# A change to a kernel

A Trainium2 kernel in raw Bass. Each change is traced through the code before it is run; then its result is given, and at the end why.

## The inputs

The reference program's inputs, by name, type and shape:

~~~text
x: float32 [8, 128, 128]
cond_1024: float32 [8, 128]
fside_Bx1x1024x16_0: float32 [8, 1, 128, 16]
L0_cond_router_W: float32 [256, 8]
L0_cond_router_bias: float32 [8]
L0_cond_w1: float32 [128, 256]
L0_cond_w3: float32 [128, 256]
L0_cond_w2: float32 [256, 128]
L0_cond_W1e: float32 [8, 128, 128]
L0_cond_W2e: float32 [8, 128, 128]
L0_ffn_router_w: float32 [8, 128]
L0_ffn_w1: float32 [128, 1536]
L0_ffn_w2: float32 [1536, 128]
L1_cond_W_z: float32 [128, 128]
L1_cond_U_z: float32 [128, 128]
L1_cond_C_z: float32 [128, 128]
L1_cond_b_z: float32 [128]
L1_cond_W_r: float32 [128, 128]
L1_cond_U_r: float32 [128, 128]
L1_cond_C_r: float32 [128, 128]
L1_cond_b_r: float32 [128]
L1_cond_W: float32 [128, 128]
L1_cond_U: float32 [128, 128]
L1_cond_C: float32 [128, 128]
L1_cond_b: float32 [128]
L1_ffn_W1: float32 [8, 128, 512]
L1_ffn_b1: float32 [8, 512]
L1_ffn_W2: float32 [8, 512, 128]
L1_ffn_b2: float32 [8, 128]
L1_ffn_gate_w: float32 [128, 8]
L1_ffn_gate_b: float32 [8]
L1_ffn_temperature: float32 []
L2_cond_W: float32 [128, 128]
L2_cond_fc_bias: float32 [128]
L2_ffn_gate_w: float32 [128, 8]
L2_ffn_gate_b: float32 [8]
L2_ffn_w1: float32 [8, 128, 512]
L2_ffn_b1: float32 [8, 512]
L2_ffn_w2: float32 [8, 512, 128]
L2_ffn_b2: float32 [8, 128]
L3_cond_Wx: float32 [128, 128]
L3_cond_Wh: float32 [128, 128]
L3_cond_b: float32 [128]
L3_ffn_P_w: float32 [64, 128]
L3_ffn_U1: float32 [12, 64]
L3_ffn_U2: float32 [12, 64]
L3_ffn_U3: float32 [12, 64]
L3_ffn_W1: float32 [12, 512, 128]
L3_ffn_W2: float32 [12, 128, 512]
L3_ffn_b2: float32 [12, 128]
~~~

## The kernel

This version passes the check below. Parts that the changes do not touch are left out, as marked.

~~~python
from contextlib import ExitStack
import concourse.bass as bass
from concourse import mybir
F32 = mybir.dt.float32
F32R = mybir.dt.float32r
ALU = mybir.AluOpType
ACT = mybir.ActivationFunctionType
AX = mybir.AxisListType
P = 128
B, T, D = 8, 128, 128
CT = 32
CHUNKS = T // CT
N = CT * B
TILES = N // P
E = 8
E3 = 12
NR3 = 3
F = 512
Q = F // P
R = 16
DA = 64
LU = E * Q // 2
# ... lines 23 to 30 left out
HOLD = 4
MID_SLOT = 7
GRU_SLOT = L0_UNITS.index(("F", 5, 0)) + 5
def layer_units(stream, k, first=0, last=LU):
    return [(stream, i, k) for i in range(first, last)]
UNITS = L0_UNITS[:-HOLD] + layer_units("A", 0) + L0_UNITS[-HOLD:]
# ... lines 37 to 40 left out
SLOTS = len(UNITS) + 2
AT = {u: n for n, u in enumerate(UNITS)}
A_START = AT["A", 0, 0]
C3 = AT["A", 0, CHUNKS - 1]
UP_HI_SLOTS = [8 + e for e in range(E)], [A_START + 4 + 2 * e for e in range(E)]
W1_SLOTS = [AT[stream, i, k] for k in (1, 2) for stream, i in zip("AAABBB", (7, 9, 11, 7, 9, 11))]
def unit(n):
    return UNITS[n] if 0 <= n < len(UNITS) else ("", 0, 0)
def fills_y(u):
    return u[0] in "CF" and u[:2] != ("C", 0) or u[0] in "AB" and u[1] % 2 == 1
DOWNS = [n for n, u in enumerate(UNITS) if fills_y(u)]
def gru_steps(n):
    if n >= A_START:
        return [n - A_START + CT] if n - A_START < (CHUNKS - 1) * CT else []
    return []
def beat(n, quarter):
    g = 4 * (n - GRU_SLOT) + quarter
    if not GRU_SLOT <= n < A_START or g // 3 >= CT or g % 3 == 2:
        return None, None
    return (g // 3, None) if g % 3 == 0 else (None, g // 3)
def rnn_steps(n):
    return [2 * (n - C3), 2 * (n - C3) + 1] if C3 <= n < C3 + CT else []
L3_ADDR, L3_SCORE, L3_DW, W2_SLOT = [C3 + CT // 2 + i for i in (0, 1, 9, 6)]
POOL_FIRST = [0, 1, 2, 4]
AHEAD = [C3 + CT - 4 + 2 * j for j in range(3)]
def x_early(n):
    stream, i, k = unit(n)
    return [("logits0", k)] if (stream, i) == ("A", 0) else [("logits1", k)] if (stream, i) == ("B", 0) else []
def x_mid(n):
    names = [(name, unit(n - lag)[2]) for name, lag, place in (
        ("c", 4, ("C", 5)), ("f", 4, ("F", 5)), ("logits", 5, ("C", 5)), ("sum0", 3, ("A", LU - 1)),
        ("sum1", 3, ("B", LU - 1)), ("w0", 6, ("A", 0)), ("w1", 6, ("B", 0))) if unit(n - lag)[:2] == place]
    return names
def x_late(n):
    names = [("mid", m) for m in range(3) if n == MID_SLOT]
    names += [("zp", unit(n - 3)[2])] if unit(n - 3)[:2] == ("A", LU - 1) else []
    names += [(name, 0) for name, slot in (("addr", L3_ADDR), ("score", L3_SCORE), ("dw", L3_DW)) if slot == n]
    names += [("down", n - W2_SLOT)] if 0 <= n - W2_SLOT < E3 else []
    return names
X = []
for n in range(SLOTS):
    X += x_early(n) + x_mid(n) + x_late(n)
X += [("sum1", CHUNKS - 1)]
M_PRO, M_L3 = 2, 4
U_X, Y_L3 = 2, 2 * E3 // 4
def m_of(*name):
    return M_PRO + X.index(name)
U0_L3 = U_X + len(UNITS)
Y0_L3 = len(DOWNS)
M0_L3 = M_PRO + len(X)
def routed(l, k):
    return 2 * k + l + 1 + ((l, k) == (1, CHUNKS - 1))
def at(start, n):
    return slice(start, start + n)
def made_by_act(n):
    return sum(stream in "FAB" or stream == "C" and i > 1 for stream, i, c in UNITS[:n + 1])
class OwnOrder:
    def __init__(self, engine, sem):
        self.engine, self.sem, self.n = engine, sem, 0
    def __call__(self, instruction):
        instruction.then_inc(self.sem, 1)
        self.n += 1
        self.engine.wait_ge(self.sem, self.n)
def adaln_ffn_program(nc, a, out):
    with ExitStack() as ctx:
        def sb(name, shape, dtype=F32, scope=ctx):
            return scope.enter_context(nc.sbuf_tensor(name, shape, dtype))
        def parts(name, shape):
            return sb(name + "_hi", shape, F32R), sb(name + "_lo", shape, F32R)
        def psum(name):
            return ctx.enter_context(nc.psum_tensor(name, [P, 512], F32))
        def sem(name):
            return ctx.enter_context(nc.semaphore(name))
        ident = sb("ident", [P, P])
# ... lines 115 to 158 left out
        NG = TILES * NR3 * E3
        l3_cmp_a = sb("l3_cmp_a", [P, NG * E3])
        with ExitStack() as raw:
            stage = sb("stage", [P, E3 * F], scope=raw)
            l3_up_turned = sb("l3_up_turned", [P, E3, F], scope=raw)
# ... lines 164 to 172 left out
        scaled[1] = sb("scaled_lo", [P, E3, N], F32R)
        hid3[1] = sb("hid3_lo", [P, 2, 512], F32R)
        with ExitStack() as layers:
            with ExitStack() as raw:
                l1_up_raw = sb("l1_up_raw", [P, E, F], scope=raw)
            l1_up_lo = sb("l1_up_lo", [P, E, F], F32R, scope=layers)
            l1_up_hi = sb("l1_up_hi", [P, E, F], F32R, scope=layers)
            l1_dn = sb("l1_dn", [P, E, Q, D], scope=layers)
        with ExitStack() as raw:
            w2_raw = sb("w2_raw", [P, E3 * F], scope=raw)
        l3_dn_lo = sb("l3_dn_lo", [P, E3, Q, D], F32R)
        l3_dn = (sb("l3_dn_hi", [P, E3, Q, D], F32R), l3_dn_lo)
        with ExitStack() as early:
            l0_up = sb("l0_up", [P, E, P], scope=early)
            l0_dn = sb("l0_dn", [P, E, D], scope=early)
            l0_w13 = sb("l0_w13", [P, 2, 2 * P], scope=early)
            l0_w2 = sb("l0_w2", [P, 2, D], scope=early)
            silu = sb("silu", [P, 512], scope=early)
            act = sb("act", [P, 512], scope=early)
            gru_c = sb("gru_c", [P, 3 * D], scope=early)
            relu = sb("relu", [P, 2, 512], scope=early)
# ... lines 194 to 235 left out
        pair_w = sb("pair_w", [P, 4 * D], F32R)
        U = [psum("U0"), psum("U1")]
        Y = [psum("Y0"), psum("Y1")]
        M = [psum("M0"), psum("M1")]
        ZR = psum("ZR")
        HH = psum("HH")
        consts = sem("consts")
        ld_first, ld_l0f = sem("ld_first"), sem("ld_l0f")
        ld_x, ld_small, ld_l0, ld_gru = sem("ld_x"), sem("ld_small"), sem("ld_l0"), sem("ld_gru")
        ld_l1, ld_l2, ld_w1, ld_w2 = sem("ld_l1"), sem("ld_l2"), sem("ld_w1"), sem("ld_w2")
        u_full, u_free = sem("u_full"), sem("u_free")
        y_full, y_free = sem("y_full"), sem("y_free")
        m_full, m_free = sem("m_full"), sem("m_free")
        e_full, ga_full, gd_full = sem("e_full"), sem("ga_full"), sem("gd_full")
        l3_hid = sem("l3_hid")
        set_up = sem("set_up")
        l0_sig, silu_done = sem("l0_sig"), sem("silu_done")
        gru_zr, gru_gates, gru_rh = sem("gru_zr"), sem("gru_gates"), sem("gru_rh")
        gru_hh, gru_cand, gru_h, gru_keep = sem("gru_hh"), sem("gru_cand"), sem("gru_h"), sem("gru_keep")
        l1_split, z_scaled, pre_full, l2_gelu = sem("l1_split"), sem("z_scaled"), sem("pre_full"), sem("l2_gelu")
        up_hi, up_split = sem("up_hi"), sem("up_split")
        w1_turned, w1_hi, w1_split, w2_hi = sem("w1_turned"), sem("w1_hi"), sem("w1_split"), sem("w2_hi")
        zeros, scaled_odd = sem("zeros"), sem("scaled_odd")
        soft_gap, soft_tanh, comb_ready = sem("soft_gap"), sem("soft_tanh"), sem("comb_ready")
        b_full, b_free = sem("b_full"), sem("b_free")
        scaled_hi, scaled_all = sem("scaled_hi"), sem("scaled_all")
        l3_hid_hi, l3_hid_all = sem("l3_hid_hi"), sem("l3_hid_all")
        relu_done = sem("relu_done")
        rnn_pre, rnn_h = sem("rnn_pre"), sem("rnn_h")
        l3_consts, l3_ready, out_done = sem("l3_consts"), sem("l3_ready"), sem("out_done")
        dve_own, pool_own = sem("dve_own"), sem("pool_own")
        L0_LOADS, L0F_LOADS, GRU_LOADS, L12_LOADS, W1_LOADS = 5, 2, 6, 2, 4
        first_loads = [
            (cond[:, :], a["cond_1024"]),
            (rows[:, 0:E], a["L0_cond_router_bias"].unsqueeze(0)),
            (rows[:, E:2 * E], a["L1_ffn_gate_b"].unsqueeze(0)),
            (rows[:, 2 * E:3 * E], a["L2_ffn_gate_b"].unsqueeze(0)),
            (rows[:, 3 * E:], a["L1_ffn_temperature"].unsqueeze(0)),
            (l0_rw[:, :, :], a["L0_cond_router_W"].rearrange("(h d) e -> d h e", h=2)),
            (l0f_rw_in[:, :], a["L0_ffn_router_w"]),
        ]
# ... lines 277 to 303 left out
        FIRST, SMALL = len(first_loads), len(small_loads)
        def broadcast_bank(c, j):
            return HH if c == 0 and j < len(AHEAD) else (HH, U[1])[j % 2]
        def low_of(j):
            return (scaled_all, POOL_FIRST.index(j) + 1) if j in POOL_FIRST else (scaled_odd, (j - 1) // 2)
        def bank_of(*name):
            return M[m_of(*name) % 2]
        block = ctx.enter_context(nc.Block())
        @block.sync
        def _(sp):
            sp.dma_start(x_in, a["x"].rearrange("b t d -> t b d")).then_inc(ld_x, 16)
            sp.dma_start(l0_w13[:, 0, :], a["L0_cond_w1"]).then_inc(ld_l0, 16)
            sp.dma_start(l0_w13[:, 1, :], a["L0_cond_w3"]).then_inc(ld_l0, 16)
            for dst, src in first_loads:
                sp.dma_start(dst, src).then_inc(ld_first, 16)
            sp.dma_start(l0_up[:, :, :], a["L0_cond_W1e"].rearrange("e c h -> c e h")).then_inc(ld_l0, 16)
            sp.dma_start(l0_w2[:, :, :], a["L0_cond_w2"].rearrange("(q p) d -> p q d", p=P)).then_inc(ld_l0, 16)
            sp.dma_start(l0_dn[:, :, :], a["L0_cond_W2e"].rearrange("e h c -> h e c")).then_inc(ld_l0, 16)
            sp.dma_start(l0f_up[:, :], a["L0_ffn_w1"]).then_inc(ld_l0f, 16)
            sp.dma_start(l0f_dn[:, :, :], a["L0_ffn_w2"].rearrange("(q p) d -> p q d", p=P)).then_inc(ld_l0f, 16)
            sp.dma_start(l1_up_raw[:, :, :], a["L1_ffn_W1"].rearrange("e d f -> d e f")).then_inc(ld_l1, 16)
            sp.dma_start(l1_dn[:, :, :, :], a["L1_ffn_W2"].rearrange("e (q p) d -> p e q d", p=P)).then_inc(ld_l1, 16)
            sp.dma_start(l2_up_raw[:, :, :], a["L2_ffn_w1"].rearrange("e d f -> d e f")).then_inc(ld_l2, 16)
            sp.dma_start(l2_dn[:, :, :, :], a["L2_ffn_w2"].rearrange("e (q p) d -> p e q d", p=P)).then_inc(ld_l2, 16)
            for b in range(W1_LOADS):
                sp.dma_start(stage[at(b * 32, 32), :].rearrange("p (j d) -> p j d", d=32),
                             a["L3_ffn_W1"].rearrange("e (j p) d -> p (e j) d", p=32)[:, :, at(b * 32, 32)]).then_inc(ld_w1, 16)
            sp.wait_ge(u_full, U_X + AT["A", LU - 1, CHUNKS - 1] + 1)
            sp.dma_start(w2_raw[:, :].rearrange("o (e h) -> o e h", e=E3),
                         a["L3_ffn_W2"].rearrange("e o h -> o e h")).then_inc(ld_w2, 16)
            for c in range(CHUNKS):
                for i in range(TILES):
                    sp.wait_ge(y_free, Y0_L3 + c * Y_L3 + (i + 1) * E3 // 4)
                    for b in range(P // CT):
                        sp.dma_start(out[i * (P // CT) + b, c * CT:(c + 1) * CT, :],
                                     acc_a[b * CT:(b + 1) * CT, i, :]).then_inc(out_done, 16)
            sp.wait_ge(out_done, CHUNKS * B * 16)
        @block.gpsimd
        def _(pool):
# ... lines 343 to 369 left out
            def gru_keep_of(step):
                h = h_gru[:, at((step - 1) % (2 * CT) * B, B)]
                if step:
                    pool.wait_ge(gru_h, step)
                pool.wait_ge(gru_gates, 2 * step + 2)
                own(nc.gpsimd.tensor_scalar(zh[:, :], zr_s[:, 0, :], -0.5, 0.5, ALU.mult, ALU.add))
                nc.gpsimd.tensor_tensor(out=keep[:, :], in0=zh[:, :], in1=h, op=ALU.mult).then_inc(gru_keep, 1)
# ... lines 377 to 386 left out
            def scaled_low(c, j):
                pool.wait_ge(scaled_hi, c * (E3 // 2) + j + 1)
                source = weighted if c else l3_weighted
                nc.gpsimd.tensor_tensor(out=scaled[1][:, 2 * j:2 * j + 2, :].rearrange("p e n -> p (e n)"),
                                        in0=source[:, j % 2, :],
                                        in1=scaled[0][:, 2 * j:2 * j + 2, :].rearrange("p e n -> p (e n)"),
                                        op=ALU.subtract).then_inc(scaled_all, 1)
            def hidden_low(c, half):
                pool.wait_ge(l3_hid_hi, 2 * c + half + 1)
                nc.gpsimd.tensor_tensor(out=hid3[1][:, half, :], in0=gated[:, half, :], in1=hid3[0][:, half, :],
                                        op=ALU.subtract).then_inc(l3_hid_all, 1)
# ... lines 398 to 407 left out
        def _(sc):
# ... lines 409 to 416 left out
            def gru_gates_of(step):
                sc.wait_ge(gru_zr, 2 * step + 1)
                nc.scalar.activation(zr_s[:, 1, :], HH[:, at(step % CT * B, B)], ACT.Tanh, scale=0.5).then_inc(gru_gates, 1)
                sc.wait_ge(gru_zr, 2 * step + 2)
                nc.scalar.activation(zr_s[:, 0, :], ZR[:, at(step % CT * B, B)], ACT.Tanh, scale=0.5).then_inc(gru_gates, 1)
            def gru_cand_of(step):
                sc.wait_ge(gru_hh, step + 1)
                nc.scalar.activation(cand[:, :], HH[:, at(N + step % CT * B, B)], ACT.Tanh).then_inc(gru_cand, 1)
            def rnn_step(step):
                sc.wait_ge(rnn_pre, step + 1)
                nc.scalar.activation(h3[:, at((step + 1) * B, B)], ZR[:, at(step % CT * B, B)], ACT.Tanh,
                                     bias=rnn_b[:, 0:1]).then_inc(rnn_h, 1)
# ... lines 429 to 445 left out
            def square_l0(n):
                stream, i, k = unit(n)
                if stream == "F":
                    sc.wait_ge(relu_done, k * 6 + i + 1)
                    nc.scalar.activation(gated[:, n % 4, :], relu[:, i % 2, :], ACT.Square).then_inc(ga_full, 1)
            def sigmoid_l0(n):
                if unit(n - 5)[:2] == ("C", 5):
                    sc.wait_ge(m_free, m_of("logits", unit(n - 5)[2]) + 1)
                    nc.scalar.activation(sig_a[:, 0:TILES * E], score[:, 0:TILES * E], ACT.Sigmoid).then_inc(l0_sig, 1)
            def softmax_tanh(count, n, r=R12):
                sc.wait_ge(soft_gap, count)
                nc.scalar.activation(r[1][:, 0:n], r[5][:, 0:n], ACT.Tanh, scale=0.5).then_inc(soft_tanh, 1)
            def routing(n):
                for l, stream in enumerate("AB"):
                    if unit(n - 1)[:2] == (stream, 0):
                        softmax_tanh(routed(l, unit(n - 1)[2]), TILES * E)
                if n == L3_SCORE + 2:
                    softmax_tanh(2 * CHUNKS, TILES * NR3 * E3, R3)
            def l2_input(n):
                if unit(n - 4)[:2] == ("A", LU - 1):
                    k = unit(n - 4)[2]
                    sc.wait_ge(pre_full, k + 1)
                    nc.scalar.activation(l2_in[:, :], bank_of("zp", k)[:, 0:N], ACT.Gelu).then_inc(l2_gelu, 1)
            def up_high(n):
                for l in range(2):
                    if n not in UP_HI_SLOTS[l]:
                        continue
                    e = UP_HI_SLOTS[l].index(n)
                    if e == 0:
                        sc.wait_ge((ld_l1, ld_l2)[l], 16 * L12_LOADS)
                        if l == 1:
                            sc.wait_ge(y_full, DOWNS.index(AT["C", 5, CHUNKS - 1]) + 1)
                    nc.scalar.activation(up[l][0][:, e, :], (l1_up_raw, l2_up_raw)[l][:, e, :], ACT.Copy).then_inc(up_hi, 1)
            def scaled_first_high(j):
                sc.wait_ge(b_free, j + 1)
                nc.scalar.activation(scaled[0][:, 2 * j:2 * j + 2, :].rearrange("p e n -> p (e n)"), l3_weighted[:, j % 2, :],
                                     ACT.Copy).then_inc(scaled_hi, 1)
            def l3_high(n):
                if n - 1 in AHEAD:
                    scaled_first_high(AHEAD.index(n - 1))
                if n in W1_SLOTS:
                    e = W1_SLOTS.index(n)
                    sc.wait_ge(w1_turned, e + 1)
                    nc.scalar.activation(l3_up[0][:, e, :], l3_up_turned[:, e, :], ACT.Copy).then_inc(w1_hi, 1)
                if 0 <= n - W2_SLOT < E3:
                    e = n - W2_SLOT
                    sc.wait_ge(m_full, m_of("down", e) + 1)
                    nc.scalar.activation(l3_dn[0][:, e, :, :].rearrange("p q d -> p (q d)"), bank_of("down", e)[:, :],
                                         ACT.Copy).then_inc(w2_hi, 1)
            for n in range(A_START):
                for quarter in range(4):
                    gates, cand_step = beat(n, quarter)
                    if gates is not None:
                        gru_gates_of(gates)
                    if cand_step is not None:
                        gru_cand_of(cand_step)
                    if quarter == 2:
                        hidden(n)
# ... lines 504 to 525 left out
            def idle(*_):
                pass
# ... lines 528 to 545 left out
        def _(dve):
            own = OwnOrder(dve, dve_own)
            v = nc.vector
            def tt(out, in0, in1, op):
                return v.tensor_tensor(out=out, in0=in0, in1=in1, op=op)
            def ts(out, in0, s1, op0, s2=None, op1=None):
                if op1 is None:
                    return v.tensor_scalar(out, in0, s1, None, op0)
                return v.tensor_scalar(out, in0, s1, s2, op0, op1)
            def stt(out, in0, scalar, in1, op0, op1):
                return v.scalar_tensor_tensor(out=out, in0=in0, scalar=scalar, in1=in1, op0=op0, op1=op1)
            def grp(t, g, n):
                return t[:, 0:g * n].rearrange("p (g n) -> p g n", g=g)
            def over(t, g, n):
                return t[:, 0:g].unsqueeze(2).to_broadcast([P, g, n])
            def by_tile(bank):
                return bank[:, 0:TILES * D].rearrange("p (i d) -> p i d", i=TILES)
            def rank_compare(scores, g, n, room, parts=range(3)):
                s = grp(scores, g, n)
                ca, cb = [t[:, 0:g * n * n].rearrange("p (g a b) -> p g a b", g=g, a=n) for t in room]
                other = s.unsqueeze(2).to_broadcast([P, g, n, n])
                mine = s.unsqueeze(3).to_broadcast([P, g, n, n])
                earlier = earlier8 if n == E else earlier12
                if 0 in parts:
                    own(tt(ca, other, mine, ALU.is_gt))
                if 1 in parts:
                    own(tt(cb, other, mine, ALU.is_equal))
                if 2 in parts:
                    own(tt(cb, cb, earlier[:, :, :].unsqueeze(1).to_broadcast([P, g, n, n]), ALU.mult))
            def rank_mask_top(g, n, k, room, r=R12, parts=range(2)):
                score, sig_a, sig_b, rank, mask, gap, top, den = r
                ca, cb = [t[:, 0:g * n * n].rearrange("p (g a b) -> p g a b", g=g, a=n) for t in room]
                if 0 in parts:
                    own(tt(ca, ca, cb, ALU.add))
                if 1 in parts:
                    own(v.tensor_reduce(out=grp(rank, g, n), in_=ca, axis=AX.X, op=ALU.add))
                    own(ts(mask[:, 0:g * n], rank[:, 0:g * n], k - 0.5, ALU.is_lt))
            def top_mask(scores, g, n, k, room):
                rank_compare(scores, g, n, room)
                rank_mask_top(g, n, k, room)
            def softmax_gaps(g, n, r=R12):
                score, sig_a, sig_b, rank, mask, gap, top, den = r
                own(v.tensor_reduce(out=top[:, 0:g], in_=grp(score, g, n), axis=AX.X, op=ALU.max))
                tt(grp(gap, g, n), grp(score, g, n), over(top, g, n), ALU.subtract).then_inc(soft_gap, 1)
            def softmax_terms(count, g, n, r=R12):
                m = g * n
                score, sig_a, sig_b, rank, mask, gap, top, den = r
                dve.wait_ge(soft_tanh, count)
                own(ts(sig_b[:, 0:m], sig_a[:, 0:m], -1.0, ALU.mult, 1.0, ALU.add))
                own(v.reciprocal(sig_b[:, 0:m], sig_b[:, 0:m]))
                own(stt(sig_a[:, 0:m], sig_a[:, 0:m], 1.0, sig_b[:, 0:m], ALU.add, ALU.mult))
# ... lines 597 to 609 left out
            def h_of(step):
                return h_gru[:, at(step % (2 * CT) * B, B)]
            def gru_reset(step):
                h = h_of(step - 1)
                dve.wait_ge(gru_gates, 2 * step + 1)
                if step:
                    dve.wait_ge(gru_h, step)
                stt(rh[:, :], zr_s[:, 1, :], 1.0, h, ALU.add, ALU.mult).then_inc(gru_rh, 1)
            def gru_update(step):
                dve.wait_ge(gru_cand, step + 1)
                dve.wait_ge(gru_keep, step + 1)
                own(stt(fresh[:, :], zr_s[:, 0, :], 1.0, cand[:, :], ALU.add, ALU.mult))
                stt(h_of(step), fresh[:, :], 0.5, keep[:, :], ALU.mult, ALU.add).then_inc(gru_h, 1)
            def split_l1(step):
                if step % CT not in (CT // 2 + 4, CT - 1):
                    return
                half = step % CT == CT - 1
                if half:
                    dve.wait_ge(gru_h, step + 1)
                src = h_gru[:, at(step // CT % 2 * N + half * (N // 2), N // 2)]
                cols = at(half * (N // 2), N // 2)
                own(v.tensor_copy(l1_x[0][:, cols], src))
                tt(l1_x[1][:, cols], src, l1_x[0][:, cols], ALU.subtract).then_inc(l1_split, 1)
# ... lines 633 to 645 left out
            GX = T * B // P
            SX = GX * E
# ... lines 648 to 678 left out
            S = TILES * E
            def f_router_compare(k):
                dve.wait_ge(l0_sig, k + 1)
                rank_compare(sig_a, TILES, E, (cmp_a, cmp_b))
            def f_router_weights(k):
                comb_b = comb_f[k % 2]
                own(tt(comb_b[:, :], sig_a[:, 0:S], mask[:, 0:S], ALU.mult))
                own(v.tensor_reduce(out=den[:, 0:TILES], in_=grp(comb_b, TILES, E), axis=AX.X, op=ALU.add))
                own(ts(den[:, 0:TILES], den[:, 0:TILES], 1e-20, ALU.add))
                own(v.reciprocal(den[:, 0:TILES], den[:, 0:TILES]))
                own(tt(grp(comb_b, TILES, E), grp(comb_b, TILES, E), over(den, TILES, E), ALU.mult))
            PAIR = [((i * 2 + e2) * D, e2, i) for e2 in range(2) for i in range(TILES)]
            def finish(n):
                stream, i, k = unit(n)
                if (stream, i) == ("C", 0):
                    dve.wait_ge(e_full, k + 1)
                    stt(silu[:, :], act[:, :], 1.0, U[n % 2][:, :], ALU.add, ALU.mult).then_inc(silu_done, 1)
                if (stream, i) == ("C", 1):
                    dve.wait_ge(u_full, U_X + n + 1)
                    dve.wait_ge(silu_done, k + 1)
                    stt(gated[:, n % 4, :], silu[:, :], 0.5, U[n % 2][:, :], ALU.mult, ALU.mult).then_inc(gd_full, 1)
# ... lines 700 to 716 left out
            def taken(*name):
                dve.wait_ge(m_full, m_of(*name) + 1)
                return bank_of(*name)
            def later_set_up():
# ... lines 721 to 725 left out
                own(tt(pair_bias[:, 3 * D:], pair_bias[:, 3 * D:], cond_pair[:, :], ALU.add))
                dve.wait_ge(m_free, m_of("mid", 1) + 1)
                dve.wait_ge(zeros, 7)
                own(v.tensor_copy(pair_w[0:40, :], pair_bias[:, :]))
# ... lines 730 to 733 left out
                v.tensor_copy(l3_uT[:, :], m[0:DA, 256:256 + NR3 * E3]).then_inc(m_free, 1)
                dve.wait_ge(ld_gru, 16 * GRU_LOADS)
                ts(gru_u[:, 2, :], gru_u[:, 2, :], 0.5, ALU.mult).then_inc(set_up, 1)
            def take_sums(n):
                if n == MID_SLOT + 1:
                    later_set_up()
                stream, i, k = unit(n - 4)
                if (stream, i) == ("C", 5):
                    ts(c0[k % 2][:, :], taken("c", k)[:, 0:N], 1.0 / 3.0, ALU.mult).then_inc(m_free, 1)
                if (stream, i) == ("F", 5):
                    tt(x1[:, at(k * N, N)], xT[:, at(k * N, N)], taken("f", k)[:, 0:N], ALU.add).then_inc(m_free, 1)
                stream, i, k = unit(n - 5)
                if (stream, i) == ("C", 5):
                    v.tensor_copy(score[:, 0:S], taken("logits", k)[:, 0:S]).then_inc(m_free, 1)
            def up_low(n):
                for l in range(2):
                    if n - 1 in UP_HI_SLOTS[l]:
                        e = UP_HI_SLOTS[l].index(n - 1)
                        dve.wait_ge(up_hi, l * E + e + 1)
                        tt(up[l][1][:, e, :], (l1_up_raw, l2_up_raw)[l][:, e, :], up[l][0][:, e, :],
                           ALU.subtract).then_inc(up_split, 1)
            def turn_w1(n):
                if n in W1_SLOTS:
                    e = W1_SLOTS.index(n)
                    if e == 0:
                        dve.wait_ge(ld_w1, 16 * W1_LOADS)
                    v.transpose(l3_up_turned[:, e, :], stage[:, at(e * F, F)]).then_inc(w1_turned, 1)
                if n - 2 in W1_SLOTS:
                    e = W1_SLOTS.index(n - 2)
                    dve.wait_ge(w1_hi, e + 1)
                    tt(l3_up[1][:, e, :], l3_up_turned[:, e, :], l3_up[0][:, e, :], ALU.subtract).then_inc(w1_split, 1)
            def route_f(n):
                for back in (6, 7, 8):
                    stream, i, k = unit(n - back)
                    if (stream, i) == ("C", 5):
                        if back == 6:
                            f_router_compare(k + 1)
                        elif back == 7:
                            rank_mask_top(TILES, E, 2, (cmp_a, cmp_b))
                        else:
                            f_router_weights(k)
            def add_layer(n):
                stream, i, k = unit(n)
                if stream and stream in "AB" and i % 2 == 1:
                    j, e = DOWNS.index(n), i // 2
                    acc, comb_l = ((acc_a, comb_a), (acc_b, comb_b))[stream == "B"]
                    if e == 0:
                        dve.wait_ge(comb_ready, routed(int(stream == "B"), k))
                    for part in range(TILES):
                        add_expert(j, [(t * D, t, t, e) for t in range(TILES)], part, acc, comb_l, e == 0)
            def routing_scores(l, k):
                bank = taken(f"logits{l}", k)
                tt(grp(score, TILES, E), grp(bank, TILES, E),
                   bc[:, (1 + l) * E:(2 + l) * E].unsqueeze(1).to_broadcast([P, TILES, E]), ALU.add).then_inc(m_free, 1)
                dve.wait_ge(m_free, m_of(f"logits{l}", k) + 1)
                if l == 0:
                    own(ts(score[:, 0:S], score[:, 0:S], inv_temp[:, 0:1], ALU.mult))
                softmax_gaps(TILES, E)
            def layer_sums(n):
# ... lines 793 to 798 left out
                if (stream, i) == ("B", LU - 1):
                    tt(x3[:, at(k * N, N)], x1[:, at(k * N, N)], taken("sum1", k)[:, 0:N], ALU.add).then_inc(m_free, 1)
                stream, i, k = unit(n - 4)
                if (stream, i) == ("A", LU - 1):
# ... lines 803 to 823 left out
            def l3_gather(c):
                dve.wait_ge(rnn_h, (c + 1) * CT)
                v.tensor_copy(l3_in.rearrange("p (b t) -> p b t", b=B),
                              h3[:, at(c * N + B, N)].rearrange("p (t b) -> p b t", b=B)).then_inc(l3_ready, 1)
            def l3_residual(c):
                v.tensor_copy(x3_c.rearrange("p (b t) -> p b t", b=B),
                              x3[:, at(c * N, N)].rearrange("p (t b) -> p b t", b=B)).then_inc(l3_ready, 1)
            def l3_address(idx, bank):
                dve.wait_ge(m_full, idx + 1)
                v.tensor_copy(addr, bank[0:DA, 0:N]).then_inc(m_free, 1)
            GR = TILES * NR3
            def l3_scores(idx, bank):
                dve.wait_ge(m_full, idx + 1)
                v.tensor_copy(R3[0][:, :], bank[:, 0:GR * E3]).then_inc(m_free, 1)
                dve.wait_ge(m_free, idx + 1)
                softmax_gaps(GR, E3, R3)
            def l3_compare(parts=range(3)):
                rank_compare(R3[0], GR, E3, (l3_cmp_a, l3_cmp_b), parts)
            def l3_mask(parts=range(2)):
                rank_mask_top(GR, E3, 3, (l3_cmp_a, l3_cmp_b), R3, parts)
            def l3_weights(idx, bank):
                dve.wait_ge(m_full, idx + 1)
                own(v.tensor_copy(dwT[0:44, :], bank[0:44, 0:N]))
                tt(dwT[32:44, :], bank[32:44, 0:N], dwT[32:44, :], ALU.subtract)
                v.tensor_copy(dwT_third[0:E3, :], bank[0:E3, N:]).then_inc(m_free, 1)
            def taken_late(n):
                if n == L3_ADDR:
                    l3_address(m_of("addr", 0), bank_of("addr", 0))
                if n == L3_SCORE:
                    l3_scores(m_of("score", 0), bank_of("score", 0))
                if n == L3_DW:
                    l3_weights(m_of("dw", 0), bank_of("dw", 0))
                if 0 <= n - W2_SLOT < E3:
                    e = n - W2_SLOT
                    dve.wait_ge(w2_hi, e + 1)
                    hi, lo = [half[:, e, :, :].rearrange("p q d -> p (q d)") for half in l3_dn]
                    tt(lo, bank_of("down", e)[:, :], hi, ALU.subtract).then_inc(m_free, 1)
            def l3_scale_first(j):
                dve.wait_ge(b_full, j + 1)
                bank = broadcast_bank(0, j)
                if j >= 2:
                    dve.wait_ge(*low_of(j - 2))
                tt(l3_weighted[:, j % 2, :].rearrange("p (e n) -> p e n", e=2), bank[:, :].rearrange("p (e n) -> p e n", e=2),
                   l3_in.unsqueeze(1).to_broadcast([P, 2, N]), ALU.mult).then_inc(b_free, 1)
            def l3_first(n):
                if n == L3_ADDR:
                    l3_gather(0)
                    l3_residual(0)
                if n - L3_SCORE in (1, 2, 3):
                    if n == L3_SCORE + 1:
                        dve.wait_ge(l3_consts, 3)
                    l3_compare((n - L3_SCORE - 1,))
                if n - L3_SCORE in (4, 5):
                    l3_mask((n - L3_SCORE - 4,))
                if n == L3_SCORE + 6:
                    softmax_terms(2 * CHUNKS, GR, E3, R3)
                    softmax_combine(GR, E3, comb, R3)
                if n - 1 in AHEAD:
                    l3_scale_first(AHEAD.index(n - 1))
# ... lines 883 to 900 left out
            for n in range(A_START, SLOTS):
# ... lines 902 to 916 left out
                for part in range(0 if later else 2, 4):
                    add_l0(n - 3, part)
                layer_sums(n)
                routing(n)
                l3_first(n)
                if unit(n - 3)[1] != LU - 1:
                    add_layer(n - 3)
                up_low(n)
                turn_w1(n)
                for step in steps:
                    split_l1(step)
            def l3_scale(c, j):
                dve.wait_ge(b_full, c * (E3 // 2) + j + 1)
                bank = broadcast_bank(c, j)
                done = c * (E3 // 2) + j
                dve.wait_ge(scaled_all, done - 1 - E3 // 2 + len(POOL_FIRST))
                tt(weighted[:, j % 2, :].rearrange("p (e n) -> p e n", e=2), bank[:, :].rearrange("p (e n) -> p e n", e=2),
                   l3_in.unsqueeze(1).to_broadcast([P, 2, N]), ALU.mult).then_inc(b_free, 1)
                dve.wait_ge(b_free, done + 1)
                v.tensor_copy(scaled[0][:, 2 * j:2 * j + 2, :].rearrange("p e n -> p (e n)"),
                              weighted[:, j % 2, :]).then_inc(scaled_hi, 1)
            add_layer(len(UNITS) - 1)
            def l3_low_first(j):
                dve.wait_ge(scaled_hi, j + 1)
                tt(scaled[1][:, 2 * j:2 * j + 2, :].rearrange("p e n -> p (e n)"), l3_weighted[:, j % 2, :],
                   scaled[0][:, 2 * j:2 * j + 2, :].rearrange("p e n -> p (e n)"), ALU.subtract).then_inc(scaled_odd, 1)
            layer_sums(len(UNITS) + 2)
            for j in range(len(AHEAD), E3 // 2):
# ... lines 945 to 947 left out
            def l3(c, route_next):
# ... lines 949 to 958 left out
                sums = m0 + 2 if route_next else m0
                dve.wait_ge(m_full, sums + 1)
                if c:
                    dve.wait_ge(out_done, c * (B * 16))
# ... lines 963 to 985 left out
        def _(pe):
            def mm(out, lhsT, rhs, start=True, stop=True, shared=False):
                return nc.tensor.matmul(out, lhsT, rhs, start=start, stop=stop, skip_group_check=shared)
            def mm3(out, lhsT, rhs, first, last):
                mm(out, lhsT[0], rhs[0], first, False)
                mm(out, lhsT[1], rhs[0], False, False)
                return mm(out, lhsT[0], rhs[1], False, last)
            def tiles(t):
                return [t[:, i * P:(i + 1) * P] for i in range(TILES)]
            def wait_m(idx):
                pe.wait_ge(m_free, idx - 1)
            def transpose_tiles(bank, acc):
                for i in range(TILES):
                    last = nc.tensor.transpose(bank[:, i * P:(i + 1) * P], acc[:, i, :], ident[:, :])
                last.then_inc(m_full, 1)
# ... lines 1001 to 1016 left out
            def bank(*name):
                wait_m(m_of(*name))
                return bank_of(*name)
            def later_set_up():
                pe.wait_ge(ld_small, 16 * SMALL)
                m = bank("mid", 0)
                nc.tensor.transpose(m[:, 0:P], l2_v[:, :], ident[:, :])
                nc.tensor.transpose(m[:, P:2 * P], l2_w_in[:, :], ident[:, :]).then_inc(m_full, 1)
                m = bank("mid", 1)
                pe.wait_ge(set_up, 2)
                mm(m[0:40, 0:3 * D], cond_tok[:, 0:40], gru_c[:, :]).then_inc(m_full, 1)
                m = bank("mid", 2)
                mm(m[:, 0:2 * E * Q], b1_in[:, :], ident[0:2 * E * Q, 0:2 * E * Q])
                mm(m[:, 128:128 + DA], l3_p_in[:, :], ident[0:DA, 0:DA])
                mm(m[0:DA, 256:256 + NR3 * E3], l3_u_in[:, :], ident[0:NR3 * E3, 0:NR3 * E3]).then_inc(m_full, 1)
            def gru_inputs(chunk):
                for g, bank in ((0, ZR[:, 0:N]), (1, HH[:, 0:N]), (2, HH[:, N:2 * N])):
                    mm(bank, pair_w[:, g * D:(g + 1) * D], sel_pair[:, :], g != 2, False, True)
                    mm(bank, gru_w[:, g, :], x1[:, at(chunk * N, N)], False, False, True)
            def gru_gates_of(step):
                if step == 0:
                    pe.wait_ge(set_up, 3)
                else:
                    pe.wait_ge(gru_h, step)
                if step % CT == 0:
                    pe.wait_ge(m_free, m_of("f", step // CT) + 1)
                    gru_inputs(step // CT)
                h = h_gru[:, at((step - 1) % (2 * CT) * B, B)]
                for g in (1, 0):
                    mm((ZR, HH)[g][:, at(step % CT * B, B)], gru_u[:, g, :], h, False, False, True).then_inc(gru_zr, 1)
            def gru_cand_of(step):
                pe.wait_ge(gru_rh, step + 1)
                mm(HH[:, at(N + step % CT * B, B)], gru_u[:, 2, :], rh[:, :], False, False, True).then_inc(gru_hh, 1)
            def rnn_inputs(c):
                if c:
                    pe.wait_ge(rnn_h, c * CT)
                mm(ZR[:, 0:N], rnn_w[:, 0, :], x3[:, at(c * N, N)], True, False, True)
            def rnn_step(step):
                if step:
                    pe.wait_ge(rnn_h, step)
                mm(ZR[:, at(step % CT * B, B)], rnn_w[:, 1, :], h3[:, at(step * B, B)], False, False, True).then_inc(rnn_pre, 1)
            def wait_hidden(n):
                stream, i, k = unit(n)
                if (stream, i) == ("C", 0):
                    pe.wait_ge(silu_done, k + 1)
                elif (stream, i) == ("C", 1):
                    pe.wait_ge(gd_full, k + 1)
                else:
                    pe.wait_ge(ga_full, made_by_act(n))
# ... lines 1066 to 1153 left out
            def sums_l0(n):
# ... lines 1155 to 1162 left out
                if (stream, i) == ("C", 5):
                    pe.wait_ge(m_free, m_of("c", k) + 1)
                    m = bank("logits", k)
                    for t, x in enumerate(tiles(c0[k % 2])):
                        last = mm(m[:, t * E:(t + 1) * E], x, l0f_rw[:, :])
                    last.then_inc(m_full, 1)
            def layer_sum(n):
                stream, i, k = unit(n - 3)
                if not stream or stream not in "AB" or i != LU - 1:
                    return
                l = int(stream == "B")
                m = bank(f"sum{l}", k)
                pe.wait_ge(m_free, m_of(f"w{l}", k) + 1)
                mm(m[:, 0:N], b2[l][:, :], (combT_a, combT_b)[l][:, :], True, False, True)
                pe.wait_ge(y_free, DOWNS.index(n - 3) + 1)
                for t in range(TILES):
                    last = mm(m[:, t * P:(t + 1) * P], (acc_a, acc_b)[l][:, t, :], ident[:, :], False, True, True)
                last.then_inc(m_full, 1)
            def l2_pre(n):
                if unit(n - 4)[:2] == ("A", LU - 1):
                    k = unit(n - 4)[2]
                    pe.wait_ge(z_scaled, k + 1)
                    mm(bank_of("zp", k)[:, 0:N], l2_uT[:, :], z1m[:, :], False, True, True).then_inc(pre_full, 1)
            def l2_inner(n):
                if unit(n - 3)[:2] == ("A", LU - 1):
                    k = unit(n - 3)[2]
                    m, x = bank("zp", k), x1[:, at(k * N, N)]
                    mm(m[:, 0:N], pair_w[:, 3 * D:], sel_pair[:, :], True, False, True)
                    pe.wait_ge(m_free, m_of("sum0", k) + 1)
                    mm(m[:, 0:N], l2_wT[:, :], x, False, False, True)
                    mm(m[:, N:], l2_v[:, :], x, False, True, True).then_inc(m_full, 1)
            def comb_transposed(n):
                for l, stream in enumerate("AB"):
                    if unit(n - 6)[:2] == (stream, 0):
                        k = unit(n - 6)[2]
                        m = bank(f"w{l}", k)
                        pe.wait_ge(comb_ready, routed(l, k))
                        for t in range(TILES):
                            last = mm(m[0:E, t * P:(t + 1) * P], (comb_a, comb_b)[l][:, t * E:(t + 1) * E], ident[:, :])
                        last.then_inc(m_full, 1)
            def transpose_w2(n):
                if 0 <= n - W2_SLOT < E3:
                    e = n - W2_SLOT
                    if e == 0:
                        pe.wait_ge(ld_w2, 16)
                    m = bank("down", e)
                    for q in range(Q):
                        last = nc.tensor.transpose(m[:, q * P:(q + 1) * P],
                                                   w2_raw[:, e * F + q * P:e * F + (q + 1) * P], ident[:, :])
                    last.then_inc(m_full, 1)
            def idle(*_):
                pass
            def l3_address(c, idx, bank):
                pe.wait_ge(l3_ready, 2 * c + 1)
                wait_m(idx)
                mm(bank[0:DA, 0:N], l3_pT[:, :], l3_in).then_inc(m_full, 1)
            def l3_scores(addr_idx, idx, bank):
                wait_m(idx)
                pe.wait_ge(m_free, addr_idx + 1)
                for i in range(TILES):
                    last = mm(bank[:, i * NR3 * E3:(i + 1) * NR3 * E3], addr[:, i * P:(i + 1) * P], l3_uT[:, :])
                last.then_inc(m_full, 1)
            def l3_weights(c, idx, bank):
                pe.wait_ge(comb_ready, 2 * CHUNKS + c + (c > 0))
                wait_m(idx)
                for i in range(TILES):
                    mm(bank[0:44, i * P:(i + 1) * P], spread[:, i, :], ident[:, :])
                for i in range(TILES):
                    w = (i * NR3 + 2) * E3
                    last = mm(bank[0:E3, N + i * P:N + (i + 1) * P], comb[:, w:w + E3], ident[:, :])
                last.then_inc(m_full, 1)
            def l3_broadcast(c, j):
                if c == 0 and 0 < j <= len(AHEAD):
                    pe.wait_ge(b_free, j)
                elif c or j:
                    pe.wait_ge(b_free, c * (E3 // 2) + j - 1)
                for h in range(2):
                    last = mm(broadcast_bank(c, j)[:, h * N:(h + 1) * N], sel_expert[:, 2 * j + h, :], dwT[:, :])
                last.then_inc(b_full, 1)
            def l3_first(n):
                if n == L3_ADDR:
                    l3_address(0, m_of("addr", 0), bank_of("addr", 0))
                if n == L3_SCORE:
                    l3_scores(m_of("addr", 0), m_of("score", 0), bank_of("score", 0))
                if n == L3_DW:
                    l3_weights(0, m_of("dw", 0), bank_of("dw", 0))
                if n in AHEAD:
                    if n == AHEAD[0]:
                        pe.wait_ge(l3_consts, 4)
                        pe.wait_ge(m_free, m_of("dw", 0) + 1)
                    l3_broadcast(0, AHEAD.index(n))
            for n in range(A_START):
# ... lines 1255 to 1268 left out
            for n in range(A_START, SLOTS):
# ... lines 1270 to 1280 left out
                sums_l0(n)
                layer_sum(n)
                l2_pre(n)
                comb_transposed(n)
                down(n - 2)
                for step in rnn[1:]:
                    rnn_step(step)
                l2_inner(n)
                l3_first(n)
                transpose_w2(n)
            l3_broadcast(0, len(AHEAD))
            layer_sum(len(UNITS) + 2)
            for j in range(len(AHEAD) + 1, E3 // 2):
                l3_broadcast(0, j)
            def l3(c, step, route_next):
                m0, y0 = M0_L3 + c * M_L3, Y0_L3 + c * Y_L3
                n = 0
                for half in range(2):
                    for h in range(2):
# ... lines 1300 to 1316 left out
                                l3_scores(m0, m0 + 1, M[1])
                pe.wait_ge(l3_ready, 2 * c + 2)
                wait_m(m0 + 2 if route_next else m0)
                for i in range(TILES):
                    mm(M[0][:, i * D:(i + 1) * D], dwT_third[:, i * P:(i + 1) * P], l3_b2[:, :], True, False)
                    last = mm(M[0][:, i * D:(i + 1) * D], x3_c[:, i * P:(i + 1) * P], ident[:, :], False, True)
                last.then_inc(m_full, 1)
                if route_next:
                    l3_weights(c + 1, m0 + 3, M[1])
                n = 0
                for i in range(TILES):
                    for g in range(E3 // 4):
                        j = i * (E3 // 4) + g
                        pe.wait_ge(y_free, y0 + j - 1)
                        for q in range(2 * Q):
                            hid, w = (hid3[0], (0, 1)) if q < Q else (hid3[1], (0,))
                            if j == 0 and q % 2 == 0:
                                pe.wait_ge(l3_hid_hi if q < Q else l3_hid_all, 2 * c + q % Q // 2 + 1)
                            b = q % Q
# ... lines 1336 to 1354 left out
_INS = ["x", "cond_1024", "fside_Bx1x1024x16_0", "L0_cond_router_W", "L0_cond_router_bias", "L0_cond_w1", "L0_cond_w3",
# ... lines 1356 to 1361 left out
def kernel(**inputs):
# ... lines 1363 to 1367 left out
    for name in _INS:
        arr = np.atleast_1d(np.ascontiguousarray(inputs[name]))
        arrays[name + "_dram"] = arr
        aps[name] = nc.dram_tensor(name + "_dram", arr.shape, F32, kind="ExternalInput").ap()
    out = nc.dram_tensor("out_dram", (B, T, D), F32, kind="ExternalOutput").ap()
# ... lines 1373 to 1376 left out
~~~

## The check

Each version is built for the chip and then run in the instruction-level simulator with its race detector on. The run must end, and the outputs must be finite and agree with the reference within bounds. A version can fail by a data race, a semaphore race, a deadlock, NaN or inf, wrong values, a read of memory that it has not written, or a refusal by the build. The simulator fills memory that was never written with NaN and refuses most reads of bytes that still belong to an earlier tile.

## Change 1, to the kernel above

~~~diff
--- before.py
+++ after.py
@@ -75,7 +75,6 @@
     names = [("mid", m) for m in range(3) if n == MID_SLOT]
     names += [("zp", unit(n - 3)[2])] if unit(n - 3)[:2] == ("A", LU - 1) else []
     names += [(name, 0) for name, slot in (("addr", L3_ADDR), ("score", L3_SCORE), ("dw", L3_DW)) if slot == n]
-    names += [("down", n - W2_SLOT)] if 0 <= n - W2_SLOT < E3 else []
     return names
 X = []
 for n in range(SLOTS):
@@ -179,9 +178,10 @@
             l1_up_hi = sb("l1_up_hi", [P, E, F], F32R, scope=layers)
             l1_dn = sb("l1_dn", [P, E, Q, D], scope=layers)
         with ExitStack() as raw:
-            w2_raw = sb("w2_raw", [P, E3 * F], scope=raw)
-        l3_dn_lo = sb("l3_dn_lo", [P, E3, Q, D], F32R)
-        l3_dn = (sb("l3_dn_hi", [P, E3, Q, D], F32R), l3_dn_lo)
+            w2_raw = sb("w2_raw", [P, E3, D // 32, Q, 32], scope=raw)
+            l3_dn_turned = sb("l3_dn_turned", [P, E3, Q, D], scope=raw)
+        l3_dn_hi = sb("l3_dn_hi", [P, E3, Q, D], F32R)
+        l3_dn = (l3_dn_hi, sb("l3_dn_lo", [P, E3, Q, D], F32R))
         with ExitStack() as early:
             l0_up = sb("l0_up", [P, E, P], scope=early)
             l0_dn = sb("l0_dn", [P, E, D], scope=early)
@@ -255,6 +255,7 @@
         l1_split, z_scaled, pre_full, l2_gelu = sem("l1_split"), sem("z_scaled"), sem("pre_full"), sem("l2_gelu")
         up_hi, up_split = sem("up_hi"), sem("up_split")
         w1_turned, w1_hi, w1_split, w2_hi = sem("w1_turned"), sem("w1_hi"), sem("w1_split"), sem("w2_hi")
+        w2_turned, w2_split = sem("w2_turned"), sem("w2_split")
         zeros, scaled_odd = sem("zeros"), sem("scaled_odd")
         soft_gap, soft_tanh, comb_ready = sem("soft_gap"), sem("soft_tanh"), sem("comb_ready")
         b_full, b_free = sem("b_full"), sem("b_free")
@@ -264,7 +265,7 @@
         rnn_pre, rnn_h = sem("rnn_pre"), sem("rnn_h")
         l3_consts, l3_ready, out_done = sem("l3_consts"), sem("l3_ready"), sem("out_done")
         dve_own, pool_own = sem("dve_own"), sem("pool_own")
-        L0_LOADS, L0F_LOADS, GRU_LOADS, L12_LOADS, W1_LOADS = 5, 2, 6, 2, 4
+        L0_LOADS, L0F_LOADS, GRU_LOADS, L12_LOADS, W1_LOADS, W2_LOADS = 5, 2, 6, 2, 4, 4
         first_loads = [
             (cond[:, :], a["cond_1024"]),
             (rows[:, 0:E], a["L0_cond_router_bias"].unsqueeze(0)),
@@ -329,8 +330,11 @@
                 sp.dma_start(stage[at(b * 32, 32), :].rearrange("p (j d) -> p j d", d=32),
                              a["L3_ffn_W1"].rearrange("e (j p) d -> p (e j) d", p=32)[:, :, at(b * 32, 32)]).then_inc(ld_w1, 16)
             sp.wait_ge(u_full, U_X + AT["A", LU - 1, CHUNKS - 1] + 1)
-            sp.dma_start(w2_raw[:, :].rearrange("o (e h) -> o e h", e=E3),
-                         a["L3_ffn_W2"].rearrange("e o h -> o e h")).then_inc(ld_w2, 16)
+            for third in range(E3 // 4):
+                for b in range(W2_LOADS):
+                    sp.dma_start(w2_raw[at(b * 32, 32), at(third * 4, 4), :, :, :].rearrange("p e j q h -> p (e j) (q h)"),
+                                 a["L3_ffn_W2"].rearrange("e (j o) h -> o (e j) h", o=32)
+                                 [:, at(third * 16, 16), at(b * P, P)]).then_inc(ld_w2, 16)
             for c in range(CHUNKS):
                 for i in range(TILES):
                     sp.wait_ge(y_free, Y0_L3 + c * Y_L3 + (i + 1) * E3 // 4)
@@ -489,9 +493,8 @@
                     nc.scalar.activation(l3_up[0][:, e, :], l3_up_turned[:, e, :], ACT.Copy).then_inc(w1_hi, 1)
                 if 0 <= n - W2_SLOT < E3:
                     e = n - W2_SLOT
-                    sc.wait_ge(m_full, m_of("down", e) + 1)
-                    nc.scalar.activation(l3_dn[0][:, e, :, :].rearrange("p q d -> p (q d)"), bank_of("down", e)[:, :],
-                                         ACT.Copy).then_inc(w2_hi, 1)
+                    sc.wait_ge(w2_turned, e + 1)
+                    nc.scalar.activation(l3_dn[0][:, e, :, :], l3_dn_turned[:, e, :, :], ACT.Copy).then_inc(w2_hi, 1)
             for n in range(A_START):
                 for quarter in range(4):
                     gates, cand_step = beat(n, quarter)
@@ -757,11 +760,23 @@
                     e = W1_SLOTS.index(n)
                     if e == 0:
                         dve.wait_ge(ld_w1, 16 * W1_LOADS)
-                    v.transpose(l3_up_turned[:, e, :], stage[:, at(e * F, F)]).then_inc(w1_turned, 1)
+                    v.transpose(l3_up_turned[:, e, :].rearrange("p (q b f) -> p b q f", q=Q, f=32),
+                                stage[:, at(e * F, F)].rearrange("p (b q f) -> p b q f", q=Q, f=32)).then_inc(w1_turned, 1)
                 if n - 2 in W1_SLOTS:
                     e = W1_SLOTS.index(n - 2)
                     dve.wait_ge(w1_hi, e + 1)
                     tt(l3_up[1][:, e, :], l3_up_turned[:, e, :], l3_up[0][:, e, :], ALU.subtract).then_inc(w1_split, 1)
+            def turn_w2(n):
+                e = n - W2_SLOT
+                if 0 <= e < E3:
+                    if e % 4 == 0:
+                        dve.wait_ge(ld_w2, 16 * W2_LOADS * (e // 4 + 1))
+                    v.transpose(l3_dn_turned[:, e, :, :].rearrange("p q (j o) -> p j q o", o=32),
+                                w2_raw[:, e, :, :, :]).then_inc(w2_turned, 1)
+                if 0 <= e - 2 < E3:
+                    dve.wait_ge(w2_hi, e - 1)
+                    tt(l3_dn[1][:, e - 2, :, :], l3_dn_turned[:, e - 2, :, :], l3_dn[0][:, e - 2, :, :],
+                       ALU.subtract).then_inc(w2_split, 1)
             def route_f(n):
                 for back in (6, 7, 8):
                     stream, i, k = unit(n - back)
@@ -853,11 +868,6 @@
                     l3_scores(m_of("score", 0), bank_of("score", 0))
                 if n == L3_DW:
                     l3_weights(m_of("dw", 0), bank_of("dw", 0))
-                if 0 <= n - W2_SLOT < E3:
-                    e = n - W2_SLOT
-                    dve.wait_ge(w2_hi, e + 1)
-                    hi, lo = [half[:, e, :, :].rearrange("p q d -> p (q d)") for half in l3_dn]
-                    tt(lo, bank_of("down", e)[:, :], hi, ALU.subtract).then_inc(m_free, 1)
             def l3_scale_first(j):
                 dve.wait_ge(b_full, j + 1)
                 bank = broadcast_bank(0, j)
@@ -923,6 +933,7 @@
                     add_layer(n - 3)
                 up_low(n)
                 turn_w1(n)
+                turn_w2(n)
                 for step in steps:
                     split_l1(step)
             def l3_scale(c, j):
@@ -1200,16 +1211,6 @@
                         for t in range(TILES):
                             last = mm(m[0:E, t * P:(t + 1) * P], (comb_a, comb_b)[l][:, t * E:(t + 1) * E], ident[:, :])
                         last.then_inc(m_full, 1)
-            def transpose_w2(n):
-                if 0 <= n - W2_SLOT < E3:
-                    e = n - W2_SLOT
-                    if e == 0:
-                        pe.wait_ge(ld_w2, 16)
-                    m = bank("down", e)
-                    for q in range(Q):
-                        last = nc.tensor.transpose(m[:, q * P:(q + 1) * P],
-                                                   w2_raw[:, e * F + q * P:e * F + (q + 1) * P], ident[:, :])
-                    last.then_inc(m_full, 1)
             def idle(*_):
                 pass
             def l3_address(c, idx, bank):
@@ -1287,7 +1288,6 @@
                     rnn_step(step)
                 l2_inner(n)
                 l3_first(n)
-                transpose_w2(n)
             l3_broadcast(0, len(AHEAD))
             layer_sum(len(UNITS) + 2)
             for j in range(len(AHEAD) + 1, E3 // 2):
@@ -1323,6 +1323,8 @@
                 last.then_inc(m_full, 1)
                 if route_next:
                     l3_weights(c + 1, m0 + 3, M[1])
+                if c == 0:
+                    pe.wait_ge(w2_split, E3)
                 n = 0
                 for i in range(TILES):
                     for g in range(E3 // 4):
~~~

### Trace

1. The diff, hunk by hunk.
- `x_late`: the twelve `("down", e)` names leave `X`; `m_of`, M bank parity and `M0_L3` shift.
- Allocation: `w2_raw` becomes [P, 12, 4, 4, 32]; new `l3_dn_turned` [P, 12, 4, 128] in the `raw` scope; `l3_dn_hi` is now allocated before `l3_dn_lo`.
- New semaphores `w2_turned`, `w2_split`; `W2_LOADS = 4`.
- SP: one W2 DMA becomes 3 × 4 DMAs of 32 partitions, all on `ld_w2`.
- ACT `l3_high`: copies from `l3_dn_turned` after `w2_turned`, no longer from PSUM.
- DVE `turn_w1`: the transpose gets 4-D patterns. New `turn_w2`: waits on `ld_w2`, transposes, subtracts.
- DVE `taken_late`: the "down" subtract goes. `turn_w2(n)` joins the slot loop.
- PE: `transpose_w2` goes; `pe.wait_ge(w2_split, E3)` is added for `c == 0`.

2. Does removing "down" keep the M counts consistent? The removed PE block carried `ld_w2`, `wait_m` and 12 increments of `m_full`. The removed DVE block carried the `w2_hi` wait and 12 increments of `m_free`. Producer, consumer and `X` each lose 12. The number is even, so the parity of `M0_L3` is unchanged. Names inside the window can change bank, but the printed users take `bank_of` and `m_of` from the same `X`. The ordering of `l3_dn` before the PE reads it moves to `w2_split`, covered in step 8.

3. Addresses. Each `w2_raw` is 12·512·4 = 24,576 B per partition. If freed scopes are reused from the same base A, `w2_raw` holds [A, A+24K) and `l3_dn_turned` holds [A+24K, A+48K). After the scope closes, `l3_dn_hi` lands on `w2_raw` and `l3_dn_lo` lands on `l3_dn_turned`. The peak stays 48 KiB, the same as `layers` (3 × 16 KiB), so there is no growth. Both tensors have the expert as outer free index, 2,048 B each.
- ACT writes `l3_dn_hi[e]` over `w2_raw[e]` after `sc.wait_ge(w2_turned, e + 1)`, which follows the transpose that read `w2_raw[e]`.
- The subtract writes `l3_dn_lo[e]` in place over `l3_dn_turned[e]` after `dve.wait_ge(w2_hi, e - 1)`; for expert index e−2 that is count (e−2)+1, ACT's copy.
Both overwrites are ordered per expert.

4. What else lay under `l3_dn_turned`? The range [A+24K, A+48K) covers the upper half of `l1_up_hi` and all of `l1_dn` ([A+32K, A+48K)). In the old code these bytes were `l3_dn_hi`, written by ACT behind `m_full`, that is behind the PE. Now the DVE transpose writes them, and its only new wait is `ld_w2`, which follows `sp.wait_ge(u_full, ...)` for the up matmul of unit ("A", 15, 3). The readers of `l1_dn` are in `down`, which is left out. Experts 0 to 3 cover `l1_up_hi` only; expert 4, at slot C3+26, is the first over `l1_dn`. `add_layer(n - 3)` runs earlier in the DVE slot. Whether it orders that write depends on the layout of `UNITS` and on `add_expert`, both left out, so nothing is concluded here.

5. The W2 data layout. The source view is `o (e j) h` of shape [32, 48, 512]; the slice `at(third*16, 16), at(b*P, P)` gives [32, 16, 128]. The destination `p (e j) (q h)` is [32, 16, 128], so the shapes agree. Hence `w2_raw[b*32+o, e, j, q, h] = W2[e, j*32+o, b*128+q*32+h]`. The DVE transposes 32×32 blocks within a partition group, so `l3_dn_turned[b*32+h, e, q, j*32+o] = W2[e, d=j*32+o, b*128+q*32+h]`. The hidden unit at partition b*32+h, block q, is f = b*128+q*32+h. The old layout had f = q*128+p.

6. Does `turn_w1` follow that permutation? The input is split `(b q f)` and the output `(q b f)`, so old column j = b*4+q moves to position q*128+b*32+f. Old column b*128+q*32+f now sits in block q at offset b*32+f, which matches step 5. Two points stay open. A per-hidden bias, if layer 3 has one, would be in left-out lines. The printed `turn_w1` covers only the six entries of `W1_SLOTS` while `l3_up_turned` has 12 rows, and lines 164 to 172 are left out. Both transposes are SBUF to SBUF in fp32 with three free dims; the Trainium skill does not say whether the builder takes a 4-D operand for a DVE transpose.

7. The `ld_w2` waits. SP waits once on `u_full`, then issues all twelve `dma_start(...).then_inc(ld_w2, 16)` with no wait between the thirds. The total is 192. The DVE waits are `16 * W2_LOADS * (e // 4 + 1)`:
- e = 0: `ld_w2 >= 64`, then reads `w2_raw[:, 0]` on all 128 partitions, written by DMAs 0 to 3.
- e = 4: `ld_w2 >= 128`, needing DMAs 4 to 7.
- e = 8: `ld_w2 >= 192`, all twelve.
Does 64 mean that DMAs 0 to 3 have landed? The Trainium skill, "DMA: Bandwidth & Descriptors", states that completion is not FIFO per issuing engine. It also states that when DMAs in flight share one semaphore, increments from a later one can fill a count meant for an earlier one. Each DMA here has a slowest dim of 32, so 16 engines each add 1. A fast engine may post increments for DMAs 4 to 11 while a slow one is still writing DMA 2, and the count passes 64 with part of expert 0 missing. Nothing on SP holds third 1 back until third 0 completes. The other printed waits on loads take the whole total: `16 * W1_LOADS`, `16 * GRU_LOADS`, `16 * L12_LOADS`, `16 * SMALL`, and the old `ld_w2, 16` for one DMA. The `out_done` wait at `c * (B * 16)` counts 8 stores per chunk, and the next chunk's stores sit behind `y_free`. The waits at 64 and 128 can therefore be met by different sets of increments; only the wait at 192 is sound.

8. Do the new counts end? ACT increments `w2_hi` in `l3_high(n)` for n from C3+22 to C3+33. The subtract for expert 11 needs e = 13, slot C3+35. The passing code already runs `n - 1 in AHEAD` with `AHEAD[2] = C3+32` and "down" 11 at C3+33, but `SLOTS` depends on left-out lines 37 to 40. If `SLOTS` is C3+35 or less, `w2_split` stops short of 12 and the PE waits for ever late in `l3(0, ...)`. The layout cannot be formed from the printed lines. ACT waits on `w2_turned` for the DVE's transpose of the same expert, the same shape as the `w1_turned` pair, and the DVE waits on ACT's copy of two experts back, so no cycle appears in the printed order.

9. Neighbours on the DVE. The transpose of expert e and the subtract of expert e−2 touch different bytes. The subtract reads the output of a transpose whose completion reached it through `w2_turned` and `w2_hi`. `split_l1`, next in line, uses `l1_x` and `h_gru`, which the hunk does not touch.

10. Weighing. The wait `ld_w2 >= 64` at slot `W2_SLOT` is ambiguous by construction: twelve DMAs in flight on one semaphore, waited at a third of the total. It comes before the first W2 transpose, before the possible overwrite of `l1_dn` at expert 4, and before any shortfall of `w2_split`. A build refusal of the 4-D transpose would come earlier but is unsupported by any printed line. The detector might instead report the stale read of `w2_raw` as a data race. The forecast is a semaphore race on `ld_w2` at `e == 0`.

Verdict before the run: it fails with a semaphore race (chance of passing: 10 in 100).

### Result

The version failed with a semaphore race.

~~~text
SemaphoreRace: DVE (I-4750) waits for semaphore $110 ld_w2 >= 64, which can be met by SP (I-76) (incremented it to 16), SP (I-77) (incremented it to 32), SP (I-78) (incremented it to 48), SP (I-79) (incremented it to 64) and also by SP (I-84) (incremented it to 144), SP (I-85) (incremented it to 160), SP (I-86) (incremented it to 176), SP (I-87) (incremented it to 192): on hardware the wait may pass after either.
~~~

## Trying a fix

Step 7 found it: `ld_w2 >= 64` was meant for I-76 to I-79, while I-84 to I-87 also fit. SP must hold each third until the previous one lands. Step 8's possible shortfall of `w2_split` would be mended by a tail of `turn_w2` calls.

~~~diff
--- before.py
+++ after.py
@@ -332,4 +332,6 @@
             sp.wait_ge(u_full, U_X + AT["A", LU - 1, CHUNKS - 1] + 1)
             for third in range(E3 // 4):
+                if third:
+                    sp.wait_ge(ld_w2, 16 * W2_LOADS * third)
                 for b in range(W2_LOADS):
                     sp.dma_start(w2_raw[at(b * 32, 32), at(third * 4, 4), :, :, :].rearrange("p e j q h -> p (e j) (q h)"),
@@ -948,4 +950,6 @@
                               weighted[:, j % 2, :]).then_inc(scaled_hi, 1)
             add_layer(len(UNITS) - 1)
+            for n in range(SLOTS, W2_SLOT + E3 + 2):
+                turn_w2(n)
             def l3_low_first(j):
                 dve.wait_ge(scaled_hi, j + 1)
~~~

SP waits for 64 and 128 before thirds 1 and 2, so every later increment is ordered after those that each DVE wait counts. The tail supplies any missing subtractions, for 12 in all, and is empty if `SLOTS` already reaches C3+36. It waits only for ACT copies issued in the loop. No space is added. The overwrite of `l1_dn` and the permuted order of the hidden units, with left-out users, remain the main risks. Chance of passing: 85 in 100.

The patched version passed the check.

The run confirms that holding each third until the previous one has landed closes the fault in the simulator; the patched version was not run on a chip. It is a cure, but it orders more than needed: thirds of W2 no longer overlap in flight, and SP stands at each wait. One semaphore per third would keep that overlap, so the "must" before the patch is too strong: SP need not hold the thirds back. The `turn_w2` tail rests on the left-out layout behind `SLOTS`.

## Why change 1 failed

The rule comes from the Trainium skill, "DMA: Bandwidth & Descriptors": each DMA engine posts its own increment, completion is not FIFO per issuing engine, and a later DMA can fill an earlier count. Before the change, one DMA was waited at its full 16.

A chip can be harmed too: that page reports stale partitions on trn2 from this pattern, which here would be transposed as weights (not run).

The trace in hindsight. Step 7 decided it. The message names only the wait at 64; it says nothing of the one at 128, which is a partial count of the same kind.

Step 6 is false in "only the six entries of `W1_SLOTS`": `k in (1, 2)` times six pairs gives 12, one per row of `l3_up_turned`.

Steps 3 and 4 rested on guessed addresses, steps 4, 6 and 8 on left-out lines. The patched version keeps the lines of the change: the 4-D transposes build, the permutation gives right values, and no race over `l1_dn` was reported. `w2_split` reaches 12 with the added tail in place. All this holds for the simulator.

To carry over. When one DMA is split into groups that are consumed in stages, check each wait for a partial count: every increment that it does not count must be ordered after the wait itself, or after all the increments that it does count. An issuer that waits for each group before it starts the next gives that order; with one semaphore per group, each wait takes the full count of its own semaphore.
